# A change to a kernel

A Trainium2 kernel in raw Bass. Each change is traced through the code before it is run; then its result is given, and at the end why.

## The inputs

From the reference program:

~~~python
kernel_name = 'mk_pixart_resid_d1_seqx_r4_e6dc56'
~~~

The reference program's inputs, by name, type and shape:

~~~text
x: float32 [4, 512, 256]
cond_1024: float32 [4, 256]
ctx_1024: float32 [4, 512, 256]
mask_BxS_bf0: bool [4, 512]
mask_BxS2_bf0: bool [4, 512]
L0_xcond_n1_w: float32 [6, 512, 256]
L0_xcond_n1_b: float32 [6, 512]
L0_xcond_n2_w: float32 [6, 512, 256]
L0_xcond_n2_b: float32 [6, 512]
L0_xcond_n3_w: float32 [6, 512, 256]
L0_xcond_n3_b: float32 [6, 512]
L0_xcond_qkv_w: float32 [6, 768, 256]
L0_xcond_so_w: float32 [6, 256, 256]
L0_xcond_cq_w: float32 [6, 256, 256]
L0_xcond_ck_w: float32 [6, 256, 256]
L0_xcond_cv_w: float32 [6, 256, 256]
L0_xcond_co_w: float32 [6, 256, 256]
L0_xcond_f1_w: float32 [6, 1024, 256]
L0_xcond_f1_b: float32 [6, 1024]
L0_xcond_f2_w: float32 [6, 256, 1024]
L0_xcond_f2_b: float32 [6, 256]
L0_ffn_router_w: float32 [256, 8]
L0_ffn_router_b: float32 [8]
L0_ffn_w1: float32 [8, 256, 512]
L0_ffn_b1: float32 [8, 512]
L0_ffn_w2: float32 [8, 512, 256]
L0_ffn_b2: float32 [8, 256]
~~~

## The kernel

This version passes the check below. Parts that the changes do not touch are left out, as marked.

~~~python
from contextlib import ExitStack
import numpy as np
import concourse.bass as bass
from concourse import mybir
F32, BF16, U8, U32 = mybir.dt.float32, mybir.dt.bfloat16, mybir.dt.uint8, mybir.dt.uint32
ALU, ACT, AX = mybir.AluOpType, mybir.ActivationFunctionType, mybir.AxisListType.X
NL, D, H, DFF, HD = 6, 256, 16, 1024, 16
B, S = 4, 512
T = B * S
NE, FE, CAP = 8, 512, 640
P = 128
# ... lines 12 to 19 stand in the diff
CHUNK_PLACES = {
    "HV": [1, 3], "T1": [4, 5, 6, 7], "HT": [5, 6], "HQ": [7, 8], "HK": [10, 11],
    "T2": [11, 12], "O": [13, 14], "LT": [19, 20],
}
# ... lines 24 to 47 left out
class Place:
    def __init__(self):
        self.layer = 0
    def at(self, count, per_layer):
# ... lines 52 to 56 left out
def run_slots(eng, place, head0, slot):
# ... lines 58 to 67 left out
    slot(2 * NJ, p2=True, p1=False, tail=True, head=False)
    slot(2 * NJ + 1, p2=False, p1=False, tail=True, head=False)
def build(nc, a, out):
    with ExitStack() as top:
        sb = lambda name, shape, dt=F32: top.enter_context(nc.sbuf_tensor(name, shape, dt))
        x = sb("x", [P, NT, D])
        mod = sb("mod", [P, 3 * NL, 4, B])
        ident = sb("ident", [P, P])
# ... lines 76 to 84 stand in the diff
        sem = lambda name: ctx.enter_context(nc.semaphore(name))
        NN = 3 * NL
        NG = -(-NN // 4)
        condT = sb("condT", [P, KD, 32])
        nw = sb("nw", [P, NN, KD, 2 * D])
        nb = sb("nb", [P, NN, 4])
        gb = sb("gb", [P, NG, 2 * D])
        mask8 = sb("mask8", [2 * B, S // 4], U32)
        st = sb("pst", [P, NT, 6])
        mv = sb("pmv", [P, NT, 2])
        lnv = sb("plnv", [P, NT])
        y0 = sb("py0", [P, NT])
        ve = sb("pve", [P, NT])
        t1 = sb("pt1", [P, NT])
        ps = ctx.enter_context(nc.psum_tensor("pps", [P, 8, 512], F32))
# ... lines 100 to 124 left out
        def _(pool):
            pool.memset(condT[:, :, :], 0.0).then_inc(s_condz, 1)
            pool.memset(ident[:, :], 0.0).then_inc(s_const, 1)
            pool.memset(identb[:, :], 0.0).then_inc(s_const, 1)
            pool.memset(eps[:, :], EPS).then_inc(s_const, 1)
# ... lines 130 to 134 left out
        def _(pe):
            pe.wait_ge(s_cond, 16)
            for g in range(NG):
                pe.wait_ge(s_nw[g], 16 * min(4, NN - 4 * g))
                for k in range(KD):
                    for j in range(4):
                        mm = nc.tensor.matmul(ps[32 * j:32 * j + 32, g, :], condT[:, k, :], nw[:, min(4 * g + j, NN - 1), k, :],
                                              start=(k == 0), stop=(k == KD - 1))
                mm.then_inc(s_gb, 1)
            pe.wait_ge(s_const, 5)
            for g in range(NG):
# ... lines 146 to 148 left out
                for m in range(4):
                    tr = nc.tensor.transpose(ps[:, 5 + g % 2, m * P:(m + 1) * P], gb[:, g, m * P:(m + 1) * P], ident[:, :])
                tr.then_inc(s_gbT, 1)
        @blk.scalar
        def _(act):
            act.preload_act_table_set(EXP_SET)
            for g in range(NG):
                act.wait_ge(s_gb, g + 1)
                nc.scalar.activation(gb[:, g, :], ps[:, g, :], ACT.Copy).then_inc(s_gbc, 1)
            act.wait_ge(s_const, 5)
            act.wait_ge(s_rs, 1)
            nc.scalar.activation(lnv[:, :], mv[:, :, 1], ACT.Ln, bias=eps[:, 0:1]).then_inc(s_rs, 1)
            act.wait_ge(s_rs, 2)
            nc.scalar.activation(y0[:, :], lnv[:, :], ACT.Exp, scale=-0.5).then_inc(s_rs, 1)
        @blk.vector
        def _(dve):
            n = [0]
            def link(ins):
                n[0] += 1
                ins.then_inc(s_d, 1)
                dve.wait_ge(s_d, n[0])
            dve.wait_ge(s_mask, 32)
            nc.vector.tensor_scalar(maskrow[:, :], mask8[:, :].bitcast(U8), MASKED, None, ALU.mult).then_inc(s_d, 1)
            n[0] += 1
            dve.wait_ge(s_x, 16)
            for t in range(NT):
                ins = nc.vector.bn_stats(st[:, t, :], x[:, t, :])
                ins.then_inc(s_d, 1)
            n[0] += NT
            dve.wait_ge(s_d, n[0])
            for t in range(NT):
                nc.vector.bn_aggr(mv[:, t, :], st[:, t, :]).then_inc(s_d, 1)
            n[0] += NT
            dve.wait_ge(s_d, n[0])
            nc.vector.tensor_scalar(ve[:, :], mv[:, :, 1], EPS, None, ALU.add).then_inc(s_rs, 1)
# ... lines 184 to 187 left out
            for t in range(NT):
                ins = nc.vector.tensor_scalar(x[:, t, :], x[:, t, :], mv[:, t, 0:1], y0[:, t:t + 1],
                                              ALU.subtract, ALU.mult)
                ins.then_inc(s_d, 1)
            n[0] += NT
            dve.wait_ge(s_nb, 16)
            for g in range(NG):
                dve.wait_ge(s_gbT, g + 1)
                w = min(4, NN - 4 * g)
                for m in range(4):
                    src = ps[:, 5 + g % 2, m * P:m * P + 32 * w].rearrange("p (j c) -> p j c", j=w)[:, :, 0:B]
                    ins = nc.vector.tensor_tensor(mod[:, 4 * g:4 * g + w, m, :], src,
                                                  nb[:, 4 * g:4 * g + w, m:m + 1].to_broadcast([P, w, B]), ALU.add)
                    if m == 3:
                        ins.then_inc(s_gbfree, 1)
                    else:
                        ins.then_inc(s_d, 1)
                        n[0] += 1
# ... lines 206 to 212 stand in the diff
        wself = sb("wself", [P, 4, KD, D])
        wcross = sb("wcross", [P, 4, KD, D])
        wf1 = sb("wf1", [P, KD, DFF])
        wf2 = sb("wf2", [P, FT, D])
        f1b = sb("f1b", [P, FT])
        f2b = sb("f2b", [P, D])
        qs = [sb(f"qstack{i}", [ROWS, H, S], BF16) for i in range(2)]
        ks = [sb(f"kstack{i}", [ROWS, H, S], BF16) for i in range(2)]
# ... lines 221 to 241 left out
        mv = sb("mv", [P, TT, 2])
        lnv = sb("lnv", [P, TT])
        y0 = sb("y0", [P, TT])
        ve = sb("ve", [P, TT])
        fence_at = sb("fence_at", [P, 1])
        bounce = [nc.dram_tensor(f"bounce{i}", (3, D, S), BF16, kind="Internal").ap() for i in range(2)]
# ... lines 248 to 335 left out
        def norms(place, k, what, add=0):
# ... lines 337 to 344 left out
        def _(sp):
# ... lines 346 to 353 left out
            def load_cross_ffn(k):
# ... lines 355 to 359 left out
                sp.dma_start(f2b[:, :], at_layer("f2b", k).to_broadcast([P, D])).then_inc(s_wffn, 16)
# ... lines 361 to 373 left out
            def load_stack(j, hf):
# ... lines 375 to 380 left out
                for w, (stack, order) in enumerate(((qs, Q_PARTS), (ks, K_PARTS))):
                    for r, part in enumerate(order):
                        sp.dma_start(stack[j % 2][HD * r:HD * (r + 1), heads, :],
                                     bounce[w][part].rearrange("(c h) n -> c h n", h=H)[:, heads, :]).then_inc(s_stack[hf], 16)
                row = j % NJ
                sp.dma_start(ks[j % 2][MASK_ROW:MASK_ROW + 1, heads, :],
                             maskrow[row:row + 1, None, :].to_broadcast([1, 8, S])).then_inc(s_stack[hf], 16)
# ... lines 388 to 395 left out
            def slot(k, p2, p1, tail, head):
# ... lines 397 to 400 left out
                if head and is_cross(k + 1):
                    wait_filled(sp, place, k, "HV", 1)
                    b = (k + 1) % B
                    sp.dma_start(ctxT[:, :, :], a["ctxT"].rearrange("(k p) n -> p k n", p=P)[:, :, b * S:(b + 1) * S]).then_inc(s_ctx, 16)
# ... lines 405 to 411 left out
                if head:
                    write_parts(k + 1)
                    load_stack(k + 1, 0)
                if p1:
# ... lines 416 to 421 stand in the diff
            place = Place()
            def stack_ones(i):
                pool.memset(qs[i][MASK_ROW:ROWS, :, :], 1.0).then_inc(s_init, 1)
                pool.memset(ks[i][MASK_ROW:ROWS, :, :], 1.0).then_inc(s_init, 1)
            stack_ones(0)
            pool.wait_ge(s_init, 2)
            def split(k, j, w):
# ... lines 429 to 433 left out
                nc.gpsimd.tensor_tensor(rot[:, 0, :], ropep[:, 0, :], ropep[:, 1, :], ALU.subtract).then_inc(s_rot, 1)
                nc.gpsimd.tensor_tensor(rot[:, 1, :], ropep[:, 2, :], ropep[:, 3, :], ALU.add).then_inc(s_rot, 1)
                pool.wait_ge(s_hi, done + 1)
                nc.gpsimd.tensor_tensor(rot[:, :, :], rot[:, :, :], parts[:, 0, :, :], ALU.subtract).then_inc(s_r1, 1)
                pool.wait_ge(s_mid, done + 1)
                nc.gpsimd.tensor_tensor(parts[:, 2, :, :], rot[:, :, :], parts[:, 1, :, :], ALU.subtract).then_inc(s_low, 1)
# ... lines 440 to 445 left out
            def slot(k, p2, p1, tail, head):
# ... lines 447 to 449 left out
                if tail and is_cross(k - 2):
                    j = k - 2
                    tiles = slice(TT * (j % B), TT * (j % B + 1))
                    pool.wait_ge(s_xnat, norms(place, k, "LT", 1))
                    pool.wait_ge(s_wffn, place.at(64 * (j // NJ + 1), 64))
                    nc.gpsimd.tensor_tensor(x[:, tiles, :], x[:, tiles, :], f2b[:, None, :].to_broadcast([P, TT, D]),
                                            ALU.add).then_inc(s_bias, 1)
            run_slots(pool, place, head0, slot)
        @blk.tensor
        def _(pe):
            place = Place()
            def begin(k, what, c):
                n = number[(k, what, c)]
                if n >= 2:
                    pe.wait_ge(s_read[n % 2], place.at(n // 2, CHUNKS_PER_LAYER // 2))
                return side[:, n % 2, :]
            def transposes(bank, tiles):
                for i, tile in enumerate(tiles):
                    tr = nc.tensor.transpose(bank[:, i * P:(i + 1) * P], tile, ident[:, :])
                tr.then_inc(s_full, 1)
            def project_T(bank, w, act_T, m):
                for k in range(KD):
                    mm = nc.tensor.matmul(bank, w[:, k, m * P:(m + 1) * P], act_T[:, k, :], start=(k == 0), stop=(k == KD - 1))
                mm.then_inc(s_full, 1)
            def project(bank, w, act_T, t0, nk):
                for i in range(2):
                    t = t0 + i
                    for k in range(nk):
                        mm = nc.tensor.matmul(bank[:, i * D:(i + 1) * D], act_T[:, k, t * P:(t + 1) * P], w[:, k, :],
                                              start=(k == 0), stop=(k == nk - 1))
                mm.then_inc(s_full, 1)
            def side_work(k, what, c):
# ... lines 482 to 515 left out
                elif what == "M":
                    j = k - 1 if c == 1 else k
                    pe.wait_ge(s_mpart, place.jobs(j, 2) + c + 1)
                    bank = begin(k, what, c)
                    for t in range(TT):
                        mm = nc.tensor.matmul(bank[0:16, t * P:(t + 1) * P], mpart[:, c, t, :, :].rearrange("p a b -> p (a b)"),
                                              identb[:, :], start=True, stop=True)
                    mm.then_inc(s_full, 1)
                elif what == "F1":
# ... lines 525 to 529 left out
                    bank = begin(k, what, c)
                    for i in range(2):
                        f = 2 * cc + i
                        for kk in range(KD):
                            mm = nc.tensor.matmul(bank[:, i * D:(i + 1) * D], wf1[:, kk, f * P:(f + 1) * P],
# ... lines 535 to 552 left out
            def pv(j, u):
# ... lines 554 to 557 left out
                for i in range(4):
                    h = 4 * g + i
                    mm = nc.tensor.matmul(psv[32 * i:32 * i + 32, 0, :], v[j % B][:, kt, (HD + 1) * h:(HD + 1) * h + 32],
# ... lines 561 to 593 left out
        def _(act):
            place = Place()
            act.preload_act_table_set(EXP_SET)
            def exp(j, u, i):
# ... lines 598 to 601 left out
                nc.scalar.activation(prob[:, 4 * (u % 2) + i, :], ps2[:, slot_of(j, n, RING2), :], ACT.Exp,
                                     scale=HD ** -0.5).then_inc(s_prob, 1)
# ... lines 604 to 637 left out
            def side_work(k, what, c):
                if what in ("HT", "LT"):
                    modulate(k, what, c)
                elif what == "T2":
                    wait_filled(act, place, k, what, c)
                    bank, read = bank_of(k, what, c)
                    nc.scalar.activation(aT[:, c, :], bank, ACT.Copy).then_inc(read, 1)
                elif what == "HV":
                    wait_filled(act, place, k, what, c)
                    bank, read = bank_of(k, what, c)
# ... lines 648 to 650 left out
                elif what == "M":
                    j = k - 1 if c == 1 else k
                    wait_filled(act, place, k, what, c)
                    bank, read = bank_of(k, what, c)
# ... lines 655 to 657 left out
                elif what == "F1":
                    wait_filled(act, place, k, what, c)
                    bank, read = bank_of(k, what, c)
                    for i in range(2):
                        f = 2 * (c % 4) + i
                        ins = nc.scalar.activation(hT[:, f, :], bank[:, i * D:(i + 1) * D], ACT.Gelu, bias=f1b[:, f:f + 1])
# ... lines 664 to 674 left out
            def slot(k, p2, p1, tail, head):
                plan = slot_chunks(k)
                ffn = tail and is_cross(k - 2)
                for u in range(SLOT_UNITS):
                    for i in range(4):
# ... lines 680 to 687 left out
                        at = 2 * u + CHUNK_STEPS.index(i)
# ... lines 689 to 704 left out
        def _(dve):
# ... lines 706 to 734 left out
            def normed(k, what, t):
                j = k - 2 if what == "LT" else k + 1
                ins = nc.vector.tensor_scalar(xnat[:, t, :], x[:, TT * (j % B) + t, :], mv[:, t, 0:1], y0[:, t:t + 1],
                                              ALU.subtract, ALU.mult)
                if t == TT - 1:
                    ins.then_inc(s_xnat, 1)
# ... lines 741 to 745 left out
            def shift_parts(j, hf):
                dve.wait_ge(s_p1free, place.jobs(j, 64) + 32 * (hf + 1))
                wait_step(step(nc.vector.tensor_copy(mpart[:, hf, :, 0, :], negmax[:, hf, :, :])))
                wait_step(step(nc.vector.tensor_tensor(mres[:, hf, :, :], negmax[:, hf, :, :], mpart[:, hf, :, 0, :], ALU.subtract)))
                nc.vector.tensor_copy(mpart[:, hf, :, 1, :], mres[:, hf, :, :]).then_inc(s_mpart, 1)
            def side_work(k, what, c):
# ... lines 752 to 754 left out
                bank, read = bank_of(k, what, c)
                if what == "T1":
                    heads = bank.rearrange("p (h e) -> p h e", h=H)
                    wait_step(step(nc.vector.reciprocal(recip[:, c, :], heads[:, :, HD])))
                    nc.vector.tensor_tensor(anat[:, c, :].rearrange("p (h d) -> p h d", h=H), heads[:, :, 0:HD],
                                            recip[:, c, :, None].to_broadcast([P, H, HD]), ALU.mult).then_inc(read, 1)
                elif what in ("HQ", "HK"):
# ... lines 762 to 767 left out
                    first, second = (cos, sin) if c == 0 else (sin, cos)
                    nc.vector.tensor_tensor(ropep[:, c, :], bank, first[:, :], ALU.mult)
                    nc.vector.tensor_tensor(ropep[:, 2 + c, :], bank, second[:, :], ALU.mult).then_inc(read, 1)
                else:
                    j = k - 2
                    t0 = TT * (j % B) + 2 * c
                    if what == "F2" and c == 0:
                        dve.wait_ge(s_bias, place.at(cross_before(j) + 1, B))
                    nc.vector.tensor_tensor(x[:, t0:t0 + 2, :], x[:, t0:t0 + 2, :], bank.rearrange("p (t d) -> p t d", t=2),
                                            ALU.add).then_inc(read, 1)
# ... lines 778 to 788 left out
            def slot(k, p2, p1, tail, head):
# ... lines 790 to 795 left out
                for u in range(SLOT_UNITS):
                    for i in range(TT):
# ... lines 798 to 801 left out
                        at = 4 * u + i
                        for what, wanted in (("HT", head), ("LT", ffn)):
# ... lines 804 to 812 left out
                            for t in range(TT):
                                if at == steps_of["tiles"][t]:
# ... lines 815 to 817 left out
                        at = 2 * u + CHUNK_STEPS.index(i)
                        for what, c in plan[at]:
                            side_work(k, what, c)
                if p1:
# ... lines 822 to 841 stand in the diff
        y0 = sb("ey0", [P, NT])
        ve = sb("eve", [P, NT])
        lg = sb("lg", [P, NT, NE])
        pr = sb("pr", [P, NT, NE])
        mx = sb("mx", [P, NT])
        top = sb("top", [P, NT, NE])
# ... lines 848 to 853 stand in the diff
        ones = sb("ones", [P, P], BF16)
# ... lines 855 to 868 stand in the diff
        s_z = sem("e_z")
        s_zTf = sem("e_zT_filled")
        s_zTr = sem("e_zT_read")
        s_logit = sem("e_logit")
        s_max = sem("e_max")
# ... lines 874 to 893 stand in the diff
            for i in range(NT // TT):
                tiles = slice(TT * i, TT * (i + 1))
# ... lines 896 to 917 stand in the diff
            pool.memset(upper[:, :], 1.0).then_inc(s_const, 1)
            pool.memset(base[:, 0, :], 0.0).then_inc(s_const, 1)
            for e in range(NE):
                pool.memset(lane[:, e:e + 1], float(e)).then_inc(s_const, 1)
# ... lines 922 to 927 stand in the diff
                tt, k = divmod(n, KD)
                pe.wait_ge(s_z, TT * tt + TT)
# ... lines 930 to 939 stand in the diff
                                          start=(k == 0), stop=(k == KD - 1))
            mm.then_inc(s_logit, 1)
            pe.wait_ge(s_pick, 1)
            pe.wait_ge(s_const, 4 + NE)
# ... lines 944 to 990 stand in the diff
            act.wait_ge(s_var, 1)
            nc.scalar.activation(lnv[:, :], mv[:, :, 1], ACT.Ln, bias=eps[:, 0:1]).then_inc(s_ln, 1)
            act.wait_ge(s_ln, 1)
            nc.scalar.activation(y0[:, :], lnv[:, :], ACT.Exp, scale=-0.5).then_inc(s_guess, 1)
            for n in range(NT // TT * KD):
                tt, k = divmod(n, KD)
                act.wait_ge(s_zTf, n + 1)
# ... lines 998 to 1021 stand in the diff
            def link(ins):
                steps[0] += 1
                ins.then_inc(s_d, 1)
                dve.wait_ge(s_d, steps[0])
            def each(make, n=NT):
                for t in range(n):
                    ins = make(t)
                    if t < n - 1:
                        steps[0] += 1
                        ins.then_inc(s_d, 1)
                link(ins)
# ... lines 1033 to 1039 stand in the diff
            dve.wait_ge(s_guess, 1)
            dve.wait_ge(s_var, 1)
            link(nc.vector.scalar_tensor_tensor(lnv[:, :], y0[:, :], -0.5, y0[:, :], ALU.mult, ALU.mult))
# ... lines 1043 to 1052 stand in the diff
            link(nc.vector.tensor_reduce(mx[:, :], lg[:, :, :], AX, ALU.max))
            nc.vector.tensor_tensor(lg[:, :, :], lg[:, :, :], wide(mx), ALU.subtract).then_inc(s_max, 1)
            dve.wait_ge(s_exp, 1)
            link(nc.vector.tensor_reduce(mx[:, :], pr[:, :, :], AX, ALU.add))
            link(nc.vector.reciprocal(lnv[:, :], mx[:, :]))
            link(nc.vector.tensor_tensor(pr[:, :, :], pr[:, :, :], wide(lnv), ALU.mult))
            each(lambda t: nc.vector.max(top[:, t, :], pr[:, t, :]))
            each(lambda t: nc.vector.max_index(idx[:, t, :], top[:, t, :], pr[:, t, :]))
            link(nc.vector.tensor_copy(idxf[:, :, :], idx[:, :, 0:2]))
            dve.wait_ge(s_const, 3 + NE)
            for i in range(2):
                link(nc.vector.tensor_tensor(pick[:, i, :, :], lane[:, None, :].to_broadcast([P, NT, NE]),
                                             idxf[:, :, i:i + 1].to_broadcast([P, NT, NE]), ALU.is_equal))
            nc.vector.tensor_tensor(pickb[:, :, :], pick[:, 0, :, :], pick[:, 1, :, :], ALU.add).then_inc(s_pick, 1)
# ... lines 1067 to 1113 stand in the diff
    g = {n: np.asarray(v) for n, v in inputs.items()}
    w = lambda n: g["L0_xcond_" + n]
    c = np.ascontiguousarray
    T_ = lambda m: m.transpose(0, 2, 1)
    order = np.arange(D).reshape(H, 2, HD // 2).transpose(1, 2, 0).reshape(-1)
    qkv = w("qkv_w")
    cos, sin = rope_tables()
    arrays = {
# ... lines 1122 to 1132 left out
        "f1b": c(w("f1_b").reshape(NL, FT, P).transpose(0, 2, 1)),
        "f2b": c(w("f2_b")),
        "cos": cos,
        "sin": sin,
        "rw": c(g["L0_ffn_router_w"]),
        "rb": c(g["L0_ffn_router_b"].reshape(1, NE)),
# ... lines 1139 to 1145 stand in the diff
    out = nc.dram_tensor("out", (T, D), F32, kind="ExternalOutput").ap()
    nc.disable_value_cache = True
    build(nc, aps, out)
    result = run_bass_kernel_spmd(nc, [{"in_" + n: v for n, v in arrays.items()}], core_ids=[0])
    return result.results[0]["out"].reshape(B, S, D)
~~~

## The check

Each version is built for the chip and then run in the instruction-level simulator with its race detector on. The run must end, and the outputs must be finite and agree with the reference within bounds. A version can fail by a data race, a semaphore race, a deadlock, NaN or inf, wrong values, a read of memory that it has not written, or a refusal by the build. The simulator fills memory that was never written with NaN and refuses most reads of bytes that still belong to an earlier tile. The race detector takes semaphore waits and drains, with what follows from them, as order. Queue order serves between TensorE's matmuls and transposes, except in the row-tile case below; on another engine it does not order a compute instruction's write after an earlier compute instruction's read, whatever the distance. It also counts as data races, when nothing orders them, two engines on one PSUM bank and 32-partition quadrant, reads included; two matmuls from different row tiles of one tiling mode into one bank and quadrant; and two Pool instructions in which different Q7 cores both read or both write the same 16 partitions, the cores being counted from each operand's start partition. A wait on an engine's compute instruction covers its earlier compute instructions. Most reads of SBUF or PSUM bytes last written under another tensor's name are refused, padding included.

## Change 1, to the kernel above

~~~diff
--- before.py
+++ after.py
@@ -12,8 +12,11 @@
 KD = D // P
 TT = S // P
 NT = T // P
+CT = CAP // P
 NJ = 2 * B
 EPS = 1e-5
+ROW = D + 4
+PAD_DMAS = NE + 1
 RING1 = 3
 RING2 = 2
 CHUNK_STEPS = (0, 2)
@@ -76,9 +79,12 @@
         identb = sb("identb", [P, P], BF16)
         eps = sb("eps", [P, 1])
         maskrow = sb("maskrow", [2 * B, S], BF16)
+        rows = nc.dram_tensor("expert_rows", (NE * CAP + T, ROW), F32, kind="Internal").ap()
+        acc = nc.dram_tensor("token_sums", (T + CAP, D), F32, kind="Internal").ap()
+        s_pad = top.enter_context(nc.semaphore("empty_rows_set"))
         prepare(nc, a, x, mod, ident, identb, eps, maskrow)
-        layers(nc, a, x, mod, ident, identb, eps, maskrow)
-        experts(nc, a, x, ident, eps, out)
+        layers(nc, a, x, mod, ident, identb, eps, maskrow, rows, acc, s_pad)
+        experts(nc, a, x, ident, eps, out, rows, acc, s_pad)
 def prepare(nc, a, x, mod, ident, identb, eps, maskrow):
     with ExitStack() as ctx:
         sb = lambda name, shape, dt=F32: ctx.enter_context(nc.sbuf_tensor(name, shape, dt))
@@ -206,7 +212,7 @@
             dve.wait_ge(s_gbfree, NG)
             dve.wait_ge(s_d, n[0])
             link(nc.vector.tensor_scalar(mod[:, :, 0:2, :], mod[:, :, 0:2, :], 1.0, None, ALU.add))
-def layers(nc, a, x, mod, ident, identb, eps, maskrow):
+def layers(nc, a, x, mod, ident, identb, eps, maskrow, rows, acc, s_pad):
     with ExitStack() as ctx:
         sb = lambda name, shape, dt=F32: ctx.enter_context(nc.sbuf_tensor(name, shape, dt))
         sem = lambda name: ctx.enter_context(nc.semaphore(name))
@@ -416,6 +422,11 @@
                     shift_rows(k, k, 0)
                 if head:
                     load_stack(k + 1, 1)
+                e = k - NJ - 2
+                if 0 <= e < NE:
+                    sp.dma_start(rows[e * CAP:(e + 1) * CAP, :], a["empty"]).then_inc(s_pad, 16)
+                if e == 0:
+                    sp.dma_start(acc[T:T + CAP, :], a["empty"][:, 0:D]).then_inc(s_pad, 16)
             run_slots(sp, place, head0, slot)
         @blk.gpsimd
         def _(pool):
@@ -822,20 +833,26 @@
                     shift_parts(k, 1)
             steps_at_loop = [0]
             run_slots(dve, place, head0, slot)
-def experts(nc, a, x, ident, eps, out):
+def experts(nc, a, x, ident, eps, out, rows, acc, s_pad):
     with ExitStack() as ctx:
         sb = lambda name, shape, dt=F32: ctx.enter_context(nc.sbuf_tensor(name, shape, dt))
         sem = lambda name: ctx.enter_context(nc.semaphore(name))
         xin = sb("xin", [P, NT, D])
-        z = sb("z", [P, NT, D])
+        zrow = sb("zrow", [P, NT, ROW])
         zT = sb("zT", [P, KD, T])
         rw = sb("rw", [P, KD, NE])
         rb = sb("rb", [P, NE])
-        b2 = sb("b2", [NE, D])
+        b2 = sb("b2", [P, NE, D])
         b1 = sb("b1", [P, NE, FE // P])
+        token = sb("token", [P, NT], U32)
         w1 = sb("w1", [P, 2, KD, FE])
         w2 = sb("w2", [P, 2, FE // P, D])
-        hg = sb("hg", [P, 2, FE // P, S])
+        xg = sb("xg", [P, 3, CT, ROW])
+        gT = sb("gT", [P, 2, KD, 3 * P])
+        hg = sb("hg", [P, 2, FE // P, 3 * P])
+        yb = sb("yb", [P, 2, CT, D])
+        gate = sb("gate", [P, NE, CT])
+        first = sb("first", [P, NE, CT])
         st = sb("est", [P, NT, 6])
         mv = sb("emv", [P, NT, 2])
         lnv = sb("elnv", [P, NT])
@@ -848,6 +865,7 @@
         idx = sb("idx", [P, NT, NE], U32)
         idxf = sb("idxf", [P, NT, 2])
         lane = sb("lane", [P, NE])
+        tokenf = sb("tokenf", [P, NT])
         pick = sb("pick", [P, 2, NT, NE])
         pickb = sb("pickb", [P, NT, NE], BF16)
         upper = sb("upper", [P, P], BF16)
@@ -855,14 +873,17 @@
         base = sb("base", [P, NT, NE])
         rank = sb("rank", [P, NT, NE])
         tot = sb("tot", [P, NT, NE])
-        we = sb("we", [P, NE, NT])
-        wT = sb("wT", [NE, T])
+        at = sb("at", [P, 2, NT])
+        kept = sb("kept", [P, 2, NT])
+        goal = sb("goal", [P, 2, NT])
+        goalu = sb("goalu", [P, 2, NT], U32)
         ps = ctx.enter_context(nc.psum_tensor("eps8", [P, 8, 512], F32))
         s_xin = [sem(f"e_xin{i}") for i in range(NT // TT)]
         s_small = sem("e_small")
         s_w = [sem(f"e_weights{i}") for i in range(2)]
         s_const = sem("e_const")
-        s_add = sem("e_sum")
+        s_sum = sem("e_sum")
+        s_acc = sem("e_acc_set")
         s_var = sem("e_var")
         s_ln = sem("e_ln")
         s_guess = sem("e_guess")
@@ -874,20 +895,24 @@
         s_exp = sem("e_exp")
         s_pick = sem("e_pick")
         s_count = sem("e_counts")
-        s_we = sem("e_gate")
-        s_wTf = sem("e_wT_filled")
-        s_wTr = sem("e_wT_read")
-        s_b2 = sem("e_b2")
-        s_b2r = sem("e_b2_read")
+        s_goal = sem("e_rows_chosen")
+        s_sent = sem("e_rows_sent")
+        s_xg = [sem(f"e_rows_loaded{i}") for i in range(3)]
+        s_gTf = sem("e_gT_filled")
+        s_gTr = sem("e_gT_read")
+        s_gate = sem("e_gate")
         s_hf = sem("e_h_filled")
         s_g = sem("e_gelu")
         s_yf = sem("e_y_filled")
         s_yr = sem("e_y_read")
+        s_yg = sem("e_y_gated")
+        s_add = sem("e_added")
         s_d = sem("e_dve")
         s_out = sem("e_out")
         FTE = FE // P
-        CH = T // S
         blk = ctx.enter_context(nc.Block())
+        PARTS = [(e, h) for e in range(NE) for h in range(2)]
+        tiles_of = lambda h: range(3) if h == 0 else range(3, CT)
         @blk.sync
         def _(sp):
             x_tiles = a["x"].rearrange("(t p) d -> p t d", p=P)
@@ -896,22 +921,34 @@
                 sp.dma_start(xin[:, tiles, :], x_tiles[:, tiles, :]).then_inc(s_xin[i], 16)
             sp.dma_start(rw[:, :, :], a["rw"].rearrange("(k p) e -> p k e", p=P)).then_inc(s_small, 16)
             sp.dma_start(rb[:, :], a["rb"].to_broadcast([P, NE])).then_inc(s_small, 16)
-            sp.dma_start(b2[:, :], a["b2"]).then_inc(s_small, 16)
+            sp.dma_start(token[:, :], a["token"]).then_inc(s_small, 16)
             sp.dma_start(b1[:, :, :], a["b1"]).then_inc(s_small, 16)
-            def load(e, i):
-                sp.dma_start(w1[:, i, :, :], e(a["w1"]).rearrange("e (k p) f -> p (e k) f", p=P)).then_inc(s_w[i], 16)
-                sp.dma_start(w2[:, i, :, :], e(a["w2"]).rearrange("e (k p) f -> p (e k) f", p=P)).then_inc(s_w[i], 16)
-            load(lambda ap: ap[0:1], 0)
-            load(lambda ap: ap[1:2], 1)
-            with sp.Fori(0, NE // 2 - 1) as pair:
-                for i in range(2):
-                    sp.wait_ge(s_yf, pair * (2 * 2 * CH) + (i + 1) * 2 * CH)
-                    load(lambda ap: ap[bass.ds(pair * 2 + (2 + i), 1)], i)
-            out_tiles = out.rearrange("(t p) d -> p t d", p=P)
-            for n in range(2 * CH):
-                sp.wait_ge(s_yr, (NE - 1) * 2 * CH + n + 1)
-                sp.dma_start(out_tiles[:, 2 * n:2 * n + 2, :], x[:, 2 * n:2 * n + 2, :]).then_inc(s_out, 16)
-            sp.wait_ge(s_out, 16 * 2 * CH)
+            sp.dma_start(b2[:, :, :].rearrange("p e d -> p (e d)"), a["b2"].to_broadcast([P, NE * D])).then_inc(s_small, 16)
+            def load_weights(e):
+                sp.dma_start(w1[:, e % 2, :, :], a["w1"][e].rearrange("(k p) f -> p k f", p=P)).then_inc(s_w[e % 2], 16)
+                sp.dma_start(w2[:, e % 2, :, :], a["w2"][e].rearrange("(k p) f -> p k f", p=P)).then_inc(s_w[e % 2], 16)
+            def load_rows(e):
+                sp.dma_start(xg[:, e % 3, :, :], rows[e * CAP:(e + 1) * CAP, :].rearrange("(j p) c -> p j c", p=P)).then_inc(s_xg[e % 3], 16)
+            for i in range(NT // TT):
+                tiles = slice(TT * i, TT * (i + 1))
+                sp.wait_ge(s_sum, i + 1)
+                sp.dma_start(acc[0:T, :].rearrange("(t p) d -> p t d", p=P)[:, tiles, :], x[:, tiles, :]).then_inc(s_acc, 16)
+            load_weights(0)
+            load_weights(1)
+            sp.wait_ge(s_sent, 16 * 2 * NT)
+            for e in range(3):
+                load_rows(e)
+            for e in range(2, NE):
+                sp.wait_ge(s_yf, 3 * (e - 2) + 3)
+                load_weights(e)
+                if e + 1 < NE:
+                    sp.wait_ge(s_add, 16 * CT * (e - 1))
+                    load_rows(e + 1)
+            sp.wait_ge(s_add, 16 * CT * NE)
+            for i in range(4):
+                part = slice(i * (T // 4), (i + 1) * (T // 4))
+                sp.dma_start(out[part, :].rearrange("(p t) d -> p (t d)", p=P), acc[part, :].rearrange("(p t) d -> p (t d)", p=P)).then_inc(s_out, 16)
+            sp.wait_ge(s_out, 16 * 4)
         @blk.gpsimd
         def _(pool):
             pool.memset(ones[:, :], 1.0).then_inc(s_const, 1)
@@ -922,6 +959,20 @@
             pool.wait_ge(s_const, 3 + NE)
             pool.affine_select(out=upper[:, :], in_=upper[:, :], compare_op=ALU.is_gt, fill=0.0, base=0,
                                pattern=[[1, P]], channel_multiplier=-1).then_inc(s_const, 1)
+            pool.wait_ge(s_pad, PAD_DMAS * 16)
+            pool.wait_ge(s_goal, 1)
+            for t in range(NT):
+                for i in range(2):
+                    pool.indirect_dma_start(rows, bass.IndirectOffsetOnAxis(goalu[:, i, t:t + 1], 0), zrow[:, t, :], None).then_inc(s_sent, 16)
+            pool.wait_ge(s_acc, 16 * (NT // TT))
+            for e in range(NE):
+                pool.wait_ge(s_xg[e % 3], 16 * (e // 3 + 1))
+                for j in range(CT):
+                    pool.wait_ge(s_yg, e * CT + j + 1)
+                    if j == 0 and e > 0:
+                        pool.wait_ge(s_add, 16 * CT * e)
+                    pool.indirect_dma_start(acc, bass.IndirectOffsetOnAxis(xg[:, e % 3, j, D:D + 1].bitcast(U32), 0), yb[:, e % 2, j, :], None,
+                                            compute_op=ALU.add).then_inc(s_add, 16)
         @blk.tensor
         def _(pe):
             for n in range(NT // TT * KD):
@@ -930,10 +981,10 @@
                 if n >= 2:
                     pe.wait_ge(s_zTr, n - 1)
                 for i in range(TT):
-                    tr = nc.tensor.transpose(ps[:, n % 2, i * P:(i + 1) * P], z[:, TT * tt + i, k * P:(k + 1) * P], ident[:, :])
+                    tr = nc.tensor.transpose(ps[:, n % 2, i * P:(i + 1) * P], zrow[:, TT * tt + i, k * P:(k + 1) * P], ident[:, :])
                 tr.then_inc(s_zTf, 1)
             pe.wait_ge(s_zTr, NT // TT * KD)
-            pe.wait_ge(s_small, 64)
+            pe.wait_ge(s_small, 80)
             for t in range(NT):
                 for k in range(KD):
                     mm = nc.tensor.matmul(ps[:, 2, t * NE:(t + 1) * NE], zT[:, k, t * P:(t + 1) * P], rw[:, k, :],
@@ -944,47 +995,53 @@
             picks = pickb[:, :, :].rearrange("p t e -> p (t e)")
             nc.tensor.matmul(ps[:, 3, 0:NT * NE], upper[:, :], picks, start=True, stop=True)
             nc.tensor.matmul(ps[:, 4, 0:NT * NE], ones[:, :], picks, start=True, stop=True).then_inc(s_count, 1)
-            pe.wait_ge(s_we, 1)
-            for t in range(NT):
-                tr = nc.tensor.transpose(ps[0:NE, 4 + t // 4, (t % 4) * P:(t % 4 + 1) * P], we[:, :, t], ident[:, :])
-            tr.then_inc(s_wTf, 1)
-            pe.wait_ge(s_wTr, 4)
-            for n in range(NT // 2):
-                if n >= 4:
-                    pe.wait_ge(s_b2r, n - 3)
-                for i in range(2):
-                    t = 2 * n + i
-                    mm = nc.tensor.matmul(ps[:, 4 + n % 4, i * D:(i + 1) * D], wT[:, t * P:(t + 1) * P], b2[:, :], start=True, stop=True)
-                mm.then_inc(s_b2, 1)
-            pe.wait_ge(s_b2r, NT // 2)
-            def pair(e0, first):
-                for i in range(2):
-                    for c in range(CH):
-                        n = i * CH + c
-                        chunk = e0 * CH + n
-                        if c == 0:
-                            pe.wait_ge(s_w[i], e0 * 16 + 32)
-                        for f in range(FTE):
-                            if not (first and n == 0):
-                                pe.wait_ge(s_g, chunk * FTE + (f + 1 - FTE))
-                            for k in range(KD):
-                                mm = nc.tensor.matmul(ps[:, f, :], w1[:, i, k, f * P:(f + 1) * P], zT[:, k, c * S:(c + 1) * S],
-                                                      start=(k == 0), stop=(k == KD - 1))
-                            mm.then_inc(s_hf, 1)
-                        for m in range(2):
-                            if not (first and n < 2):
-                                pe.wait_ge(s_yr, chunk * 2 + (m - 3))
-                            for q in range(2):
-                                for f in range(FTE):
-                                    if m == 0 and q == 0:
-                                        pe.wait_ge(s_g, chunk * FTE + (f + 1))
-                                    t = 2 * m + q
-                                    mm = nc.tensor.matmul(ps[:, 4 + 2 * (n % 2) + m, q * D:(q + 1) * D], hg[:, n % 2, f, t * P:(t + 1) * P],
-                                                          w2[:, i, f, :], start=(f == 0), stop=(f == FTE - 1))
-                            mm.then_inc(s_yf, 1)
-            pair(0, True)
-            with pe.Fori(1, NE // 2) as p:
-                pair(p * 2, False)
+            pe.wait_ge(s_goal, 1)
+            def gather_T(n):
+                e, h = PARTS[n]
+                if h == 0:
+                    pe.wait_ge(s_xg[e % 3], 16 * (e // 3 + 1))
+                for k in range(KD):
+                    if n:
+                        pe.wait_ge(s_gTr, KD * (n - 1) + k + 1)
+                    for i, j in enumerate(tiles_of(h)):
+                        tr = nc.tensor.transpose(ps[:, k, i * P:(i + 1) * P], xg[:, e % 3, j, k * P:(k + 1) * P], ident[:, :])
+                    tr.then_inc(s_gTf, 1)
+            def hidden(n):
+                e, h = PARTS[n]
+                cols = P * len(tiles_of(h))
+                pe.wait_ge(s_gTr, KD * (n + 1))
+                if h == 0:
+                    pe.wait_ge(s_w[e % 2], 32 * (e // 2 + 1))
+                for f in range(FTE):
+                    if n:
+                        pe.wait_ge(s_g, FTE * (n - 1) + f + 1)
+                    for k in range(KD):
+                        mm = nc.tensor.matmul(ps[:, 2 + f, 0:cols], w1[:, e % 2, k, f * P:(f + 1) * P], gT[:, n % 2, k, 0:cols],
+                                              start=(k == 0), stop=(k == KD - 1))
+                    mm.then_inc(s_hf, 1)
+            def outputs(n):
+                e, h = PARTS[n]
+                tiles = list(tiles_of(h))
+                for i, j in enumerate(tiles):
+                    m = 3 * e + j // 2 if h == 0 else 3 * e + 2
+                    bank = ps[:, 6 + m % 2, :]
+                    col = D * (i % 2)
+                    if col == 0 and m >= 2:
+                        pe.wait_ge(s_yr, m - 1)
+                    for f in range(FTE):
+                        if i == 0:
+                            pe.wait_ge(s_g, FTE * n + f + 1)
+                        mm = nc.tensor.matmul(bank[:, col:col + D], hg[:, n % 2, f, i * P:(i + 1) * P], w2[:, e % 2, f, :],
+                                              start=(f == 0), stop=(f == FTE - 1))
+                    if i % 2 == 1 or i == len(tiles) - 1:
+                        mm.then_inc(s_yf, 1)
+            gather_T(0)
+            hidden(0)
+            for n in range(len(PARTS)):
+                if n + 1 < len(PARTS):
+                    gather_T(n + 1)
+                    hidden(n + 1)
+                outputs(n)
         @blk.scalar
         def _(act):
             act.preload_act_table_set(EXP_SET)
@@ -998,24 +1055,25 @@
                 nc.scalar.activation(zT[:, k, tt * S:(tt + 1) * S], ps[:, n % 2, :], ACT.Copy).then_inc(s_zTr, 1)
             act.wait_ge(s_max, 1)
             nc.scalar.activation(pr[:, :, :], lg[:, :, :], ACT.Exp).then_inc(s_exp, 1)
-            act.wait_ge(s_wTf, 1)
-            for i in range(4):
-                nc.scalar.activation(wT[:, i * S:(i + 1) * S], ps[0:NE, 4 + i, :], ACT.Copy).then_inc(s_wTr, 1)
-            def pair(e0, first):
-                for i in range(2):
-                    for c in range(CH):
-                        n = i * CH + c
-                        chunk = e0 * CH + n
-                        for f in range(FTE):
-                            act.wait_ge(s_hf, chunk * FTE + (f + 1))
-                            if f == 0 and not (first and n < 2):
-                                act.wait_ge(s_yf, chunk * 2 - 2)
-                            bias = b1[:, i, f:f + 1] if first else \
-                                b1[:, bass.ds(e0 + i, 1), f:f + 1].rearrange("p a b -> p (a b)")
-                            nc.scalar.activation(hg[:, n % 2, f, :], ps[:, f, :], ACT.Gelu, bias=bias).then_inc(s_g, 1)
-            pair(0, True)
-            with act.Fori(1, NE // 2) as p:
-                pair(p * 2, False)
+            def gelu(n):
+                e, h = PARTS[n]
+                cols = P * len(tiles_of(h))
+                for f in range(FTE):
+                    act.wait_ge(s_hf, FTE * n + f + 1)
+                    if f == 0 and n >= 2:
+                        act.wait_ge(s_yf, 3 * (n // 2 - 1) + (2 if h == 0 else 3))
+                    nc.scalar.activation(hg[:, n % 2, f, 0:cols], ps[:, 2 + f, 0:cols], ACT.Gelu, bias=b1[:, e, f:f + 1]).then_inc(s_g, 1)
+            def gated(n):
+                e, h = PARTS[n]
+                act.wait_ge(s_gate, e + 1)
+                for j in tiles_of(h):
+                    act.wait_ge(s_yr, 3 * e + j // 2 + 1 if h == 0 else 3 * e + 3)
+                    nc.scalar.activation(yb[:, e % 2, j, :], yb[:, e % 2, j, :], ACT.Copy, scale=gate[:, e, j:j + 1]).then_inc(s_yg, 1)
+            gelu(0)
+            for n in range(len(PARTS)):
+                if n + 1 < len(PARTS):
+                    gelu(n + 1)
+                gated(n)
         @blk.vector
         def _(dve):
             steps = [0]
@@ -1033,7 +1091,8 @@
             for i in range(NT // TT):
                 tiles = slice(TT * i, TT * (i + 1))
                 dve.wait_ge(s_xin[i], 16)
-                link(nc.vector.tensor_tensor(x[:, tiles, :], x[:, tiles, :], xin[:, tiles, :], ALU.add))
+                nc.vector.tensor_tensor(x[:, tiles, :], x[:, tiles, :], xin[:, tiles, :], ALU.add).then_inc(s_sum, 1)
+            dve.wait_ge(s_sum, NT // TT)
             each(lambda t: nc.vector.bn_stats(st[:, t, :], x[:, t, :]))
             each(lambda t: nc.vector.bn_aggr(mv[:, t, :], st[:, t, :]))
             nc.vector.tensor_scalar(ve[:, :], mv[:, :, 1], EPS, None, ALU.add).then_inc(s_var, 1)
@@ -1043,10 +1102,12 @@
             link(nc.vector.tensor_tensor(lnv[:, :], lnv[:, :], ve[:, :], ALU.mult))
             link(nc.vector.scalar_tensor_tensor(y0[:, :], lnv[:, :], 1.5, y0[:, :], ALU.add, ALU.mult))
             for t in range(NT):
-                nc.vector.tensor_scalar(z[:, t, :], x[:, t, :], mv[:, t, 0:1], y0[:, t:t + 1],
+                nc.vector.tensor_scalar(zrow[:, t, 0:D], x[:, t, :], mv[:, t, 0:1], y0[:, t:t + 1],
                                         ALU.subtract, ALU.mult).then_inc(s_z, 1)
             wide = lambda ap: ap[:, :, None].to_broadcast([P, NT, NE])
-            dve.wait_ge(s_small, 64)
+            dve.wait_ge(s_small, 80)
+            link(nc.vector.tensor_copy(zrow[:, :, D:D + 1].rearrange("p t c -> p (t c)").bitcast(U32), token[:, :]))
+            link(nc.vector.tensor_copy(tokenf[:, :], token[:, :]))
             dve.wait_ge(s_logit, 1)
             link(nc.vector.tensor_tensor(lg[:, :, :], ps[:, 2, 0:NT * NE].rearrange("p (t e) -> p t e", e=NE),
                                          rb[:, None, :].to_broadcast([P, NT, NE]), ALU.add))
@@ -1067,47 +1128,68 @@
             link(nc.vector.tensor_tensor(mx[:, :], top[:, :, 0], top[:, :, 1], ALU.add))
             link(nc.vector.tensor_scalar(mx[:, :], mx[:, :], 1e-9, None, ALU.max))
             link(nc.vector.reciprocal(lnv[:, :], mx[:, :]))
-            link(nc.vector.tensor_tensor(pr[:, :, :], pr[:, :, :], wide(lnv), ALU.mult))
-            dve.wait_ge(s_pick, 1)
-            link(nc.vector.tensor_tensor(pr[:, :, :], pr[:, :, :], pickb[:, :, :], ALU.mult))
+            link(nc.vector.tensor_copy(zrow[:, :, D + 1:D + 2], idxf[:, :, 0:1]))
+            link(nc.vector.tensor_tensor(zrow[:, :, D + 2:D + 4], top[:, :, 0:2], lnv[:, :, None].to_broadcast([P, NT, 2]), ALU.mult))
             dve.wait_ge(s_count, 1)
             link(nc.vector.tensor_copy(tot[:, :, :], ps[:, 4, 0:NT * NE].rearrange("p (t e) -> p t e", e=NE)))
             for t in range(1, NT):
                 link(nc.vector.tensor_tensor(base[:, t, :], base[:, t - 1, :], tot[:, t - 1, :], ALU.add))
             link(nc.vector.tensor_tensor(rank[:, :, :], base[:, :, :], ps[:, 3, 0:NT * NE].rearrange("p (t e) -> p t e", e=NE), ALU.add))
-            nc.vector.scalar_tensor_tensor(we[:, :, :].rearrange("p e t -> p t e"), rank[:, :, :], float(CAP), pr[:, :, :],
-                                           ALU.is_lt, ALU.mult).then_inc(s_we, 1)
-            for n in range(NT // 2):
-                dve.wait_ge(s_b2, n + 1)
-                nc.vector.tensor_tensor(x[:, 2 * n:2 * n + 2, :], x[:, 2 * n:2 * n + 2, :],
-                                        ps[:, 4 + n % 4, :].rearrange("p (t d) -> p t d", t=2), ALU.add).then_inc(s_b2r, 1)
-            dve.wait_ge(s_b2r, NT // 2)
-            dve.wait_ge(s_we, 1)
-            def pair(e0, first):
-                for i in range(2):
-                    for c in range(CH):
-                        n = i * CH + c
-                        chunk = e0 * CH + n
-                        for m in range(2):
-                            dve.wait_ge(s_yf, chunk * 2 + (m + 1))
-                            if not (first and i == 0):
-                                dve.wait_ge(s_yr, chunk * 2 + (m + 1 - 2 * CH))
-                            for q in range(2):
-                                t = TT * c + 2 * m + q
-                                gate = we[:, i, t:t + 1] if first else \
-                                    we[:, bass.ds(e0 + i, 1), t:t + 1].rearrange("p a b -> p (a b)")
-                                ins = nc.vector.scalar_tensor_tensor(x[:, t, :], ps[:, 4 + 2 * (n % 2) + m, q * D:(q + 1) * D], gate,
-                                                                     x[:, t, :], ALU.mult, ALU.add)
-                            ins.then_inc(s_yr, 1)
-            pair(0, True)
-            with dve.Fori(1, NE // 2) as p:
-                pair(p * 2, False)
+            link(nc.vector.tensor_tensor(pick[:, :, :, :], pick[:, :, :, :], rank[:, None, :, :].to_broadcast([P, 2, NT, NE]), ALU.mult))
+            link(nc.vector.tensor_reduce(at[:, :, :], pick[:, :, :, :], AX, ALU.add))
+            link(nc.vector.tensor_scalar(kept[:, :, :], at[:, :, :], float(CAP), None, ALU.is_lt))
+            link(nc.vector.tensor_scalar(tokenf[:, :], tokenf[:, :], float(NE * CAP), None, ALU.add))
+            by_pick = idxf[:, :, :].rearrange("p t i -> p i t")
+            link(nc.vector.scalar_tensor_tensor(goal[:, :, :], by_pick, float(CAP), at[:, :, :], ALU.mult, ALU.add))
+            spare = tokenf[:, None, :].to_broadcast([P, 2, NT])
+            link(nc.vector.tensor_tensor(goal[:, :, :], goal[:, :, :], spare, ALU.subtract))
+            link(nc.vector.tensor_tensor(goal[:, :, :], goal[:, :, :], kept[:, :, :], ALU.mult))
+            link(nc.vector.tensor_tensor(goal[:, :, :], goal[:, :, :], spare, ALU.add))
+            nc.vector.tensor_copy(goalu[:, :, :], goal[:, :, :]).then_inc(s_goal, 1)
+            def gates(e):
+                dve.wait_ge(s_xg[e % 3], 16 * (e // 3 + 1))
+                g0, g1 = xg[:, e % 3, :, D + 2], xg[:, e % 3, :, D + 3]
+                link(nc.vector.tensor_scalar(first[:, e, :], xg[:, e % 3, :, D + 1], float(e), None, ALU.is_equal))
+                link(nc.vector.tensor_tensor(gate[:, e, :], g0, first[:, e, :], ALU.mult))
+                link(nc.vector.tensor_scalar(first[:, e, :], first[:, e, :], -1.0, 1.0, ALU.mult, ALU.add))
+                link(nc.vector.tensor_tensor(first[:, e, :], first[:, e, :], g1, ALU.mult))
+                nc.vector.tensor_tensor(gate[:, e, :], gate[:, e, :], first[:, e, :], ALU.add).then_inc(s_gate, 1)
+            def read_T(n):
+                e, h = PARTS[n]
+                cols = P * len(tiles_of(h))
+                for k in range(KD):
+                    dve.wait_ge(s_gTf, KD * n + k + 1)
+                    if k == 0 and n >= 2:
+                        dve.wait_ge(s_hf, FTE * (n - 1))
+                    nc.vector.tensor_copy(gT[:, n % 2, k, 0:cols], ps[:, k, 0:cols]).then_inc(s_gTr, 1)
+            def biased(n):
+                e, h = PARTS[n]
+                if h == 0 and e >= 2:
+                    dve.wait_ge(s_add, 16 * CT * (e - 1))
+                for first_tile, count in (((0, 2), (2, 1)) if h == 0 else ((3, 2),)):
+                    m = 3 * e + (first_tile // 2 if h == 0 else 2)
+                    dve.wait_ge(s_yf, m + 1)
+                    nc.vector.tensor_tensor(yb[:, e % 2, first_tile:first_tile + count, :],
+                                            ps[:, 6 + m % 2, 0:count * D].rearrange("p (t d) -> p t d", t=count),
+                                            b2[:, e:e + 1, :].to_broadcast([P, count, D]), ALU.add).then_inc(s_yr, 1)
+            gates(0)
+            read_T(0)
+            for n in range(len(PARTS)):
+                if n + 1 < len(PARTS):
+                    if n % 2 == 1:
+                        gates((n + 1) // 2)
+                    read_T(n + 1)
+                biased(n)
 def rope_tables():
     half = HD // 2
     inv = np.float32(1.0) / np.power(np.float32(10000.0), (np.arange(half, dtype=np.float32) / np.float32(half))).astype(np.float32)
     ang = (np.arange(S, dtype=np.float32)[:, None] * inv.astype(np.float32)).astype(np.float32)
     rows = np.repeat(ang.T, H, axis=0).astype(np.float64)
     return np.cos(rows).astype(np.float32), np.sin(rows).astype(np.float32)
+def empty_rows():
+    rows = np.zeros((CAP, ROW), np.float32)
+    rows[:, D] = (T + np.arange(CAP, dtype=np.uint32)).view(np.float32)
+    return rows
 def kernel(**inputs):
     import concourse.bacc as bacc
     from concourse.bass_utils import run_bass_kernel_spmd
@@ -1139,7 +1221,9 @@
         "w1": c(g["L0_ffn_w1"]),
         "b1": c(g["L0_ffn_b1"].reshape(NE, FE // P, P).transpose(2, 0, 1)),
         "w2": c(g["L0_ffn_w2"]),
-        "b2": c(g["L0_ffn_b2"]),
+        "b2": c(g["L0_ffn_b2"].reshape(1, NE * D)),
+        "token": c(np.arange(T, dtype=np.uint32).reshape(NT, P).T),
+        "empty": empty_rows(),
     }
     nc = bacc.Bacc("TRN2", target_bir_lowering=False, num_devices=1)
     aps = {n: nc.dram_tensor("in_" + n, v.shape, mybir.dt.from_np(v.dtype), kind="ExternalInput").ap() for n, v in arrays.items()}
~~~

### Trace

1. The hunks, in order.
- Constants: CT = 5, ROW = 260, PAD_DMAS = 9.
- `build`: DRAM `rows` (7168 x 260), `acc` (2688 x 256), semaphore `s_pad`, all passed on to `layers` and `experts`.
- `layers`, SP `slot`: for k = 10..17 one DMA of `empty` into an expert's 640 rows; at k = 10 also zeros into acc[2048:2688].
- `experts`, tensors: zrow, b2 [P,8,256], token, xg (3 slots), gT, hg (384 wide), yb, gate, first, tokenf, at, kept, goal, goalu; z, we and wT go.
- SP: `s_sum` -> acc; weights; rows; final acc -> out.
- Pool: 32 scatters, then 40 accumulating scatters.
- PE: gather_T in banks 0-1, hidden in banks 2-5, outputs in banks 6-7.
- ACT: gelu and gated. DVE: row numbers, gates, read_T, biased.
- Host: `empty_rows`, `token`, flat `b2`.

2. Pads. Is each of the nine DMAs issued once? `e = k - NJ - 2` gives e = 0..7 for k = 10..17. The last two slots printed are 16 and 17; the looped slots are left out. With two opening slots and a loop over eight, k = 10..17 falls after the loop and runs once, which matches PAD_DMAS = 9 and 144. The printed lines do not settle the loop bounds. Pool waits for the full `PAD_DMAS * 16` before any scatter, so pads precede scatters and adds.

3. Space. Large new rows per partition: zrow 16640, b2 8192, xg 15600, gT 6144, hg 12288, yb 10240 bytes. With x, xin and zT at about 16 KiB each and w1, w2 at 8 KiB each, the total is near 150 KiB, far below 208 KiB.

4. Small loads. rw, rb, token, b1 and b2 are five DMAs, so 80; both PE and DVE wait for 80. ACT reads b1 after `s_hf`, which follows PE's wait. s_const: 3 + 8 memsets, then affine_select, makes 12 = 4 + NE. Consistent.

5. x and acc. The four adds increment `s_sum`; SP waits i + 1, and DVE waits 4 before bn_stats. Nothing writes x later, so the DMA reads stay valid. Pool waits `s_acc` 64 before its first add.

6. The removed `dve.wait_ge(s_pick, 1)`: `pick` is now overwritten in place after the pickb add reads it. Is that write ordered after the read? PE waits `s_pick`, issues the counting matmuls, and increments `s_count`; DVE waits `s_count` before tot and rank, hence before the product. That chain closes it. pr no longer needs masking: the gates come from top[:, :, 0:2] times lnv.

7. Row numbers. rank is an exclusive count, since `upper` keeps column > partition. at = the rank in the chosen expert; goal = 640 * pick + at, at most 4480 + 2047. With kept = 0 it becomes 5120 + token, at most 7167, inside 7168 rows. All are integers below 2^24, exact in fp32. The token goes through a uint32 to uint32 copy, exact too; empty rows carry 2048 + r, unique per expert. The product has three free dims, the reduce is over the innermost, and all are fp32.

8. Can two unordered scatters hit one row? Kept entries have distinct (expert, rank). If both picks of a token overflow, i = 0 and i = 1 both write row 5120 + token with no wait between. That needs a token ranked at or past 640 in both experts; the mean load is 512. The printed lines do not give the loads, so this stays data-dependent. Nothing reads those rows.

9. Accumulating scatters. Within one expert the tokens are distinct and the empties distinct, so indices do not repeat, as the Trainium skill's DMA page demands inside one DMA, and five DMAs in flight touch disjoint rows. Between experts `pool.wait_ge(s_add, 16 * CT * e)` separates a token's two adds: e = 1 waits 80, e = 7 waits 560. Since no add of expert e starts earlier, partial increments cannot fake the threshold.

10. xg slots. Loads 0, 1, 2 follow `s_sent` 512. At e = 2 SP waits s_add 80, then fills slot 0 with expert 3; at e = 6 it waits 400, then fills slot 1, last held by expert 4. s_add follows s_yg, which follows gates and outputs, so PE, DVE and Pool readers are finished. s_xg[0] goes 16, 32, 48 with earlier waits already met.

11. Weights. load_weights(2) waits s_yf 3, expert 0's last output; load_weights(7) waits 18, expert 5's. Hidden for those experts precedes its outputs on PE. s_w thresholds are 32, 64, 96, 128.

12. gT and banks 0-1. gather_T(1) k = 0 waits s_gTr 1, k = 1 waits 2; gather_T(15) waits 29 and 30. read_T(2) waits s_hf 4, all of hidden(0), before reusing gT[0]. Before gather_T(0) the s_zTr wait clears banks 0-1 and `s_goal` clears DVE's reads of banks 2-4.

13. hidden and hg. hidden(1), f = 0 waits s_g 1. gelu(2) waits s_yf 2 (outputs(0)); gelu(3) waits 3; gelu(15) waits 3 * 6 + 3 = 21, the end of expert 6. Right in each parity.

14. outputs. Expert 0 gives m = 0 (tiles 0, 1), 1 (tile 2), 2 (tiles 3, 4), three s_yf increments. m = 2 waits s_yr 1, m = 23 waits 22. The two column groups of one bank run one after the other, so the second start flag clears bits only after the first sum is complete.

15. yb. biased(4) waits s_add 80 before overwriting slot 0; biased(14) waits 480 = experts 0..5. gated waits s_yr 3e+1, 3e+1, 3e+2, 3e+3, 3e+3 for tiles 0..4, and Pool waits s_yg 5e + j + 1. The in-place ACT scale with a [P,1] operand is an allowed scale form.

16. Cycle test. PE at n = 3 does gather_T(4), hidden(4), then outputs(3); hidden(4) needs weights 2, released by outputs(1). gates(3) at n = 5 needs rows 3, released by expert 0's adds, which need gated(1), earlier on ACT. read_T(n+1) stands before biased(n), matching hidden(n+1) before outputs(n). At the last trip no further gather is requested. No cycle appears.

17. Gates. An empty row has gates 0, so it adds zero to its spare row. A real row compares column 256 + 1 with e and takes g0 or g1. Dropped picks contribute nothing, as before; b2 is inside the gated value. acc is fully written before the four final copies, which wait s_add 640.

18. Weighing. The riskiest new access is the accumulate into `acc`, closed by the per-expert s_add wait. What remains open is a token dropped by both experts (step 8), how the checker treats unordered indirect writes, and the unseen slot loop. No certain fault was found; the forecast is a pass, with a data race as the next likeliest.

Verdict before the run: it passes the check (chance of passing: 75 in 100).

### Result

The version passed the check.

## Why change 1 passed

A near version deadlocked:

~~~text
DeadlockException: Deadlock detected!
simulate(): machine quiescent with 37 timeline(s) still parked — deadlock:
  core 0 I-29855: parked on SemWait { wait: SyncWait { sync_type: semaphore, id: 174, ant_name: Some("e_rows_sent"), wait_mode: sem_ge_imm, wait_value: Some(512), wait_reg: None }, receive_overhead_ns: 0 }
  core 0 I-29908: parked on SemWait { wait: SyncWait { sync_type: semaphore, id: 100, ant_name: Some("empty_rows_set"), wait_mode: sem_ge_imm, wait_value: Some(144), wait_reg: None }, receive_overhead_ns: 8 }
[cut]
~~~

From that version to this one:

~~~diff
--- before.py
+++ after.py
@@ -426,5 +426,5 @@
                 if 0 <= e < NE:
                     sp.dma_start(rows[e * CAP:(e + 1) * CAP, :], a["empty"]).then_inc(s_pad, 16)
-                if e == NE:
+                if e == 0:
                     sp.dma_start(acc[T:T + CAP, :], a["empty"][:, 0:D]).then_inc(s_pad, 16)
             run_slots(sp, place, head0, slot)
~~~

The easiest place to break is the count behind `pool.wait_ge(s_pad, PAD_DMAS * 16)`: `PAD_DMAS = NE + 1` asks for nine DMAs, or 144. The code issues eight under `if 0 <= e < NE:` and a ninth under its own test on `e = k - NJ - 2`. The last printed slot is `slot(2 * NJ + 1, ...)`, k = 17, so e ends at 7. The passing `if e == 0:` is met at k = 10, and the ninth increment arrives.

The near version tested `if e == NE:`, which needs k = 18. No printed slot has that value, so `s_pad` stops at 128. Its message shows I-29908 parked on `empty_rows_set` at 144. I-29855 is parked on `e_rows_sent` at 512, because Pool's scatters stand behind the first wait and SP waits for them before `load_rows`. The rule comes from the code and the message: a wait above the sum of all increments never ends. The extra DMA also fills the spare rows `acc[T:T + CAP, :]`.

After that, `pool.wait_ge(s_add, 16 * CT * e)` keeps one expert's accumulates from overlapping the next one's. That matches the Trainium skill's DMA rule to wait for the earlier DMA's semaphore. No run here removes that line (not run).

On a chip. No chip run of this version is shown, and a pass in the simulator leaves that open.

The trace in hindsight. The forecast was right. Step 2 decided it: eight pads plus one at k = 10, nine in all, 144. Its "loop over eight" was an assumption about left-out lines; the pass confirms that at least 144 arrives.

Step 3 is loose: "near 150 KiB" recounts to about 142 KiB, and the limit is still far off.

Step 18 called the accumulate into `acc` the riskiest access, while the near version broke on the pad count that step 2 had worked out, with the loop bounds left open. The simulator pass closes step 18's doubts about the slot loop and unordered writes for this input only. Step 8's two writes to row 5120 + token stand in the passing version.

To carry over. When a DMA is issued under a condition on a slot number and a later wait counts it in a constant, evaluate the condition at the first and last slot actually issued and compare the sum of increments with the wait.
